# A change to a kernel

A Trainium2 kernel in raw Bass. Each change is traced through the code before it is run; then its result is given, and at the end why.

## The inputs

From the reference program:

~~~python
kernel_name = 'mk_hybrid_d4_jaxref_r8_be2e78'
~~~

The reference program's inputs, by name, type and shape:

~~~text
L0_attn_a_x: float32 [8, 256, 128]
L0_attn_a_in_proj_w: float32 [128, 512]
L0_attn_a_conv_w: float32 [256, 1, 4]
L0_attn_a_conv_b: float32 [256]
L0_attn_a_x_proj_w: float32 [256, 96]
L0_attn_a_dt_proj_w: float32 [64, 256]
L0_attn_a_dt_proj_b: float32 [256]
L0_attn_a_A_log: float32 [256, 16]
L0_attn_a_D: float32 [256]
L0_attn_a_out_proj_w: float32 [256, 128]
L0_attn_b_ln_g: float32 [128]
L0_attn_b_ln_b: float32 [128]
L0_attn_b_Wq: float32 [128, 128]
L0_attn_b_bq: float32 [128]
L0_attn_b_Wk: float32 [128, 128]
L0_attn_b_bk: float32 [128]
L0_attn_b_Wv: float32 [128, 128]
L0_attn_b_bv: float32 [128]
L0_ffn_gate_wi: float32 [128, 512]
L0_ffn_gate_bi: float32 [512]
L0_ffn_gate_wo: float32 [512, 128]
L0_ffn_gate_bo: float32 [128]
L0_ffn_exp_wi: float32 [8, 128, 512]
L0_ffn_exp_bi: float32 [8, 512]
L0_ffn_exp_wo: float32 [8, 512, 128]
L0_ffn_exp_bo: float32 [8, 128]
L1_attn_a_Wq: float32 [1024, 128]
L1_attn_a_bq: float32 [1024]
L1_attn_a_Wk: float32 [1024, 128]
L1_attn_a_bk: float32 [1024]
L1_attn_a_Wv: float32 [1024, 128]
L1_attn_a_bv: float32 [1024]
L1_attn_a_cqw: float32 [1024, 4]
L1_attn_a_cqb: float32 [1024]
L1_attn_a_ckw: float32 [1024, 4]
L1_attn_a_ckb: float32 [1024]
L1_attn_a_cvw: float32 [1024, 4]
L1_attn_a_cvb: float32 [1024]
L1_attn_a_Wo: float32 [128, 1024]
L1_attn_a_bo: float32 [128]
L1_attn_b_q_w: float32 [128, 128]
L1_attn_b_k_w: float32 [128, 128]
L1_attn_b_v_w: float32 [128, 128]
L1_attn_b_b_w: float32 [4, 128]
L1_attn_b_q_cw: float32 [128, 4]
L1_attn_b_k_cw: float32 [128, 4]
L1_attn_b_v_cw: float32 [128, 4]
L1_attn_b_fir_short_w: float32 [4, 32, 5]
L1_attn_b_fir_long_w: float32 [4, 32, 64]
L1_attn_b_mlp1_w: float32 [128, 144]
L1_attn_b_mlp1_b: float32 [128]
L1_attn_b_mlp2_w: float32 [4, 128]
L1_attn_b_mlp2_b: float32 [4]
L1_attn_b_logit_temp: float32 [1]
L1_attn_b_conv_res_logit: float32 [4]
L1_attn_b_norm_w: float32 [32]
L1_attn_b_o_w: float32 [128, 128]
L1_ffn_W_r: float32 [128, 128]
L1_ffn_W_k: float32 [128, 128]
L1_ffn_W_v: float32 [128, 128]
L1_ffn_mu_r: float32 [128]
L1_ffn_mu_k: float32 [128]
L2_attn_a_w_in: float32 [128, 256]
L2_attn_a_b_in: float32 [256]
L2_attn_a_w_gate: float32 [128, 256]
L2_attn_a_b_gate: float32 [256]
L2_attn_a_A: float32 [256, 16, 16]
L2_attn_a_B_ssm: float32 [256, 16]
L2_attn_a_C_ssm: float32 [256, 16]
L2_attn_a_w_out: float32 [256, 128]
L2_attn_a_b_out: float32 [128]
L2_attn_b_weight_qkv: float32 [128, 384]
L2_attn_b_out_w: float32 [128, 128]
L2_attn_b_out_b: float32 [128]
L2_ffn_W: float32 [128, 128]
L2_ffn_b: float32 [128]
L2_ffn_lora_down: float32 [4, 100]
L2_ffn_lora_up: float32 [50, 4]
L2_ffn_down_aux: float32 [100, 128]
L2_ffn_up_aux: float32 [128, 50]
L3_attn_a_W_q: float32 [128, 128]
L3_attn_a_b_q: float32 [128]
L3_attn_a_W_k: float32 [128, 128]
L3_attn_a_b_k: float32 [128]
L3_attn_a_W_v: float32 [128, 128]
L3_attn_a_b_v: float32 [128]
L3_attn_a_W_o: float32 [128, 128]
L3_attn_a_b_o: float32 [128]
L3_attn_b_w_qkv: float32 [384, 128]
L3_attn_b_w_out: float32 [128, 128]
L3_ffn_w1_w: float32 [512, 128]
L3_ffn_w1_s: float32 [512]
L3_ffn_w2_w: float32 [512, 128]
L3_ffn_w2_s: float32 [512]
L3_ffn_h1_w: float32 [512, 512]
L3_ffn_h1_s: float32 [512]
L3_ffn_h2_w: float32 [512, 512]
L3_ffn_h2_s: float32 [512]
L3_ffn_w3_w: float32 [128, 512]
L3_ffn_w3_s: float32 [128]
~~~

## The kernel

This version passes the check below. Parts that the changes do not touch are left out, as marked.

~~~python
from contextlib import ExitStack
import numpy as np
import concourse.bass as bass
from concourse import mybir
F32 = mybir.dt.float32
F16 = mybir.dt.float16
BF16 = mybir.dt.bfloat16
ALU = mybir.AluOpType
ACT = mybir.ActivationFunctionType
X = mybir.AxisListType.X
P = 128
BATCHES = 8
T = 256
SEQS = 2
TOK = SEQS * T
NT = TOK // P
PASSES = BATCHES // SEQS
TPS = T // P
# ... lines 19 to 34 left out
        self.lane, self.ins, self.at = lane, ins, at
    def then_inc(self, signal, by=1):
        self.lane.weave.raised(self.lane, signal, self.ins, by, self.at)
        return self
# ... lines 39 to 46 left out
        self.end = self.STRETCH
# ... lines 48 to 70 left out
        self.blocks = np.zeros((4, 4))
# ... lines 72 to 81 left out
class Lane:
# ... lines 83 to 89 left out
    def wait_ge(self, signal, n):
        return signal, n
    def sent(self, ins, cost, tail):
# ... lines 93 to 95 left out
    def array(self, ins, cost, narrow=False, rows=slice(0, 4), cols=slice(0, 4)):
# ... lines 97 to 99 left out
        end = begin + cost * slow
        if not narrow:
            e.clock.worked(begin, end)
        e.blocks[rows, cols] = end
# ... lines 104 to 106 left out
    def matmul(self, out, lhsT, rhs, **kw):
        n = columns(rhs)
        ins = self.real.matmul(out, lhsT, rhs, **kw)
        cost = max(n / 600, 0.223) if lhsT.dtype == F32 else max(n / 2400, 0.06)
        if "tile_position" not in kw:
            return self.array(ins, cost, n <= 4)
        r, c = kw["tile_position"]
        return self.array(ins, cost, n <= 4, slice(r // 32, (r + lhsT.shape[0] + 31) // 32),
                          slice(c // 32, (c + lhsT.shape[-1] + 31) // 32))
    def transpose(self, out, a, ident):
        return self.array(self.real.transpose(out, a, ident), 0.109)
    def activation(self, out, a, func, **kw):
        table = FUNCTION_SETS.get(func)
        if table is not None and table != self.engine.table:
            self.engine.table = table
            self.engine.free += 1.3
            if table is EXP_AND_LN:
                self.real.preload_act_table_set(EXP_AND_LN)
        return self.sent(self.real.activation(out, a, func, **kw), 0.13 + columns(out) / 1150, 0.14)
# ... lines 126 to 133 left out
    def tensor_tensor(self, out, a, b, op):
        return self.vector(self.real.tensor_tensor(out, a, b, op), columns(out), out, a, b)
# ... lines 136 to 143 left out
    def tensor_copy(self, out, a):
        return self.vector(self.real.tensor_copy(out, a), columns(out), out, a)
# ... lines 146 to 160 left out
class Weave:
# ... lines 162 to 211 left out
    def run(self):
# ... lines 213 to 228 left out
        left = [(l.engine.name, l.rank, l.asked[0].name, l.asked[1], len(l.asked[0].times))
# ... lines 230 to 232 left out
class Stream:
# ... lines 234 to 237 left out
    def ps(self, i):
        return self.m.ps[:, self.bank + i, :]
    def tiles(self, i):
        return self.ps(i).rearrange("p (t n) -> p t n", t=NT)
    def tiled(self, i, n):
        return self.m.ps[:, self.bank + i:self.bank + i + n, :]
class Arena:
    def __init__(self, m, first, size):
        self.m, self.at, self.end = m, first, first + size
    def place(self, shape, dt=F32, name="buf"):
        n = 1
        for d in shape[1:]:
            n *= d
        n *= 4 if dt == F32 else 2
        a = self.m.tensor(name, shape, dt, self.at)
        self.at += (n + 31) // 32 * 32
        assert self.at <= self.end, (name, self.at - self.end)
        return a
    def many(self, **shapes):
        return Named({k: self.place(*((s, F32) if not isinstance(s, tuple) else s), name=k)
                      for k, s in shapes.items()})
class Layer:
# ... lines 260 to 268 left out
    def past(self, lane, names=None):
        chosen = self.signals if names is None else [self.s[n] for n in names.split()]
        self.m.weave.retire(lane, chosen)
# ... lines 272 to 278 left out
def tile(a, t):
    return a[:, t * P:(t + 1) * P]
def tile_of(t):
    return slice(t * P, (t + 1) * P)
# ... lines 283 to 292 left out
def normalize(m, st, L, a, x, tok, moved, bank=0, gamma=None, beta=None, when=None, group=None):
    s = L.s
    b = a.many(stats=[P, NT, 6], moments=[P, NT, 2], shifted=[P, NT], rstd=[P, NT])
    before = st.xs
# ... lines 297 to 327 left out
    def scalar(act):
        yield from root(act)
        yield act.wait_ge(s.turned, NT)
        src = st.ps(bank) if len(moved.shape) == 2 else seqs(st.ps(bank))
# ... lines 332 to 337 left out
def mamba(m, st, x):
    w = m.w
    ED, N, RANK = 2, 16, 64
    L = Layer(m, NORM + "projected copied gated cleared convolved active low_made low_copied stepped pick thrice bc "
              "absolute decayed logged rectified delta rate dx b_spread c_spread c_copied blank decay drive state part "
              "added skipped output projected_out summed")
# ... lines 344 to 348 left out
    first, then = Arena(m, a.at, a.end - a.at), Arena(m, a.at, a.end - a.at)
    c_ = first.many(conv_in=[P, ED, SEQS, 3 + T], soft=[P, ED, TOK], low=[RANK, TOK], bc_rest=[96, TOK],
# ... lines 351 to 519 left out
    return L.run(PE=tensor, ACT=scalar, DVE=vector, POOL=pool)
SELU_ALPHA = 1.6732632423543772848170429916717
SELU_SCALE = 1.0507009873554804934193349852946
def experts(m, st, x):
# ... lines 524 to 527 left out
    RING = 3
    L = Layer(m, NORM + "up grown fell hidden down logits top both share weight scaled combined turned_w "
              "turned_copied bias summed")
# ... lines 531 to 637 left out
    return L.run(PE=tensor, ACT=scalar, DVE=vector)
def linear_attention(m, st, x):
    w = m.w
    H, D = 16, 8
    G = NT * H
    L = Layer(m, NORM + "inner_stats inner_moments inner_shifted inner_rstd inner_centred inner_turned inner_xT "
              "q k v k_bias k_inverse q_bias peak q_low q_exp total q_share kpeak k_exp k_share turned_k turned_q kt qt "
              "v_done mixed mix_done out summed")
# ... lines 646 to 654 left out
    heads = lambda q: q.rearrange("p t (h d) -> p (t h) d", d=D)
    spread = lambda q: q.unsqueeze(2).to_broadcast([P, G, D])
# ... lines 657 to 742 left out
    return L.run(PE=tensor, ACT=scalar, DVE=vector)
def windowed_attention(m, st, x):
    w = m.w
    CT, D = 8, 64
    WINDOW = 64
    NEAR = P + WINDOW
    KEYS = NEAR + P
    TURN = 64
    RING = 2
    L = Layer(m, NORM + "cleared projected copied begun convolved squared fill_q fill_k fill_v root_log root "
              "k_log k_root v_copied cosed sined rotated scaled scores exps mixed sum_log inverse normed out kept "
              "back biased summed")
# ... lines 755 to 757 left out
    b = a.many(conv_in=[P, 2, SEQS, 3 + T], conv=[P, 4, TOK], turned=[P, 2, TOK], qk=[P, 2, 2, TOK],
               square=[P, 2, TOK], k_inv=[P, 2, NT, 2], v=[P, 2, NT, P], probs=[P, RING, 2, KEYS],
# ... lines 760 to 771 left out
    def tensor(pe):
# ... lines 773 to 805 left out
        def score(u):
# ... lines 807 to 812 left out
            qs, ks = b.qk[:, g % 2, 0, :], b.qk[:, g % 2, 1, :]
            for j, h in enumerate(halves):
                pe.matmul(st.ps(2 + j)[:, 0:NEAR], ks[h, at:at + P], qs[h, at:at + NEAR], start=True, stop=False,
                          tile_position=(D * j, 0), skip_group_check=True)
# ... lines 817 to 819 left out
            for j in range(2):
                pe.matmul(st.ps(2 + j)[:, 0:KEYS], m.ident16[:, :], m.far[:, :], start=False, stop=True,
                          skip_group_check=True).then_inc(s.scores)
        def mix(u):
# ... lines 824 to 827 left out
            for bank, left in ((2, lambda t, h: v[:, TPS * q + t, h]), (3, lambda t, h: m.ones[:, :])):
                for j, h in enumerate(halves):
                    pe.matmul(st.ps(bank)[h, 0:NEAR], left(0, h), pr[:, j, 0:NEAR], start=True, stop=False,
                              tile_position=(0, D * j), skip_group_check=True)
                for j, h in enumerate(halves):
                    mm = pe.matmul(st.ps(bank)[h, P:T], left(1, h), pr[:, j, NEAR:KEYS], start=False, stop=True,
                                   tile_position=(0, D * j), skip_group_check=True)
# ... lines 835 to 841 left out
        for g in range(CT):
            more = g + 1 < CT
# ... lines 844 to 862 left out
    def scalar(act):
# ... lines 864 to 885 left out
        def square(g, r):
            k = 3 * g + r
            yield act.wait_ge(s.convolved, 3 * (k + 1))
            if g >= 1:
                yield act.wait_ge((s.scaled, s.fill_k)[r], g)
            act.activation(b.square[:, r, :], b.conv[:, place(k), :], ACT.Square).then_inc(s.squared)
# ... lines 892 to 909 left out
        def exps(u):
            g, q = part(u)
            yield act.wait_ge(s.k_root, g + 1)
            if u >= RING:
                yield act.wait_ge(s.mixed, u - RING + 1)
            for j in range(2):
                yield act.wait_ge(s.scores, 2 * u + j + 1)
                for i, (at, n) in enumerate(((0, NEAR), (NEAR, P))):
                    act.activation(b.probs[:, u % RING, j, at:at + n], st.ps(2 + j)[:, at:at + n], ACT.Exp,
                                   scale=b.k_inv[:, g % 2, TPS * q + i, j:j + 1]).then_inc(s.exps)
# ... lines 920 to 932 left out
        for g in range(CT):
            more = g + 1 < CT
# ... lines 935 to 950 left out
        act.activation(b.oT[:, 0, :], st.ps(0), ACT.Copy).then_inc(s.kept)
    def vector(ve):
# ... lines 953 to 978 left out
        def scale(g):
# ... lines 980 to 982 left out
            ve.tensor_tensor(qk, qk, b.square[:, 0, :], ALU.mult).then_inc(s.scaled)
# ... lines 984 to 996 left out
        for g in range(CT):
            more = g + 1 < CT
# ... lines 999 to 1022 left out
    def sync(sp):
        H = TURN // 2
        for g in range(CT):
            for r in range(2):
# ... lines 1027 to 1030 left out
                src, dst = b.conv[:, place(k), :], b.turned[:, r, :]
                for at in range(0, P, H):
                    to = at + H if at % TURN == 0 else at - H
                    sp.dma_start(dst[to:to + H, :], src[at:at + H, :]).then_inc(turns[r], 16)
    st.xs += 1
    return L.run(PE=tensor, ACT=scalar, DVE=vector, POOL=pool, SP=sync)
def channel_mix(m, st, x):
    w = m.w
    L = Layer(m, NORM + "cleared rest part mixed r k relued squared gated v y summed")
# ... lines 1040 to 1063 left out
    def tensor(pe):
# ... lines 1065 to 1072 left out
        yield pe.wait_ge(s.squared, 1)
# ... lines 1074 to 1076 left out
    def scalar(act):
# ... lines 1078 to 1081 left out
        act.activation(b.k[:, :], b.k[:, :], ACT.Square).then_inc(s.squared)
# ... lines 1083 to 1085 left out
    return L.run(PE=tensor, ACT=scalar, DVE=vector)
def delta_rule(m, st, x):
    w = m.w
    H, D, CH = 4, 32, 32
    LONG, SHORT = 64, 5
    PAD = LONG - 1
    PER = P // CH
    BY_PE, BY_VECTOR = 16, 30
    RING = 3
    LEVELS = 5
    S = 4
# ... lines 1097 to 1104 stand in the diff
    s = L.s
    a = Arena(m, st.first, st.size)
    n_ = normalize(m, st, L, a, x, st.tok[:, :, :], st.xT[:, :])
    xT = st.xT
    o = a.many(src=[P, 4, NT, P])
    mark = a.at
    b = a.many(v_in=[P, SEQS, PAD + T], long=[P, TOK], k=[P, NT, P], qn=[P, TOK], kn=[P, TOK], kbn=[P, TOK], beta=[P, G])
    first, then, last = (Arena(m, a.at, a.end - a.at) for _ in range(3))
# ... lines 1113 to 1131 stand in the diff
        yield pe.wait_ge(s.xT, 1)
        for r in range(3):
            pe.matmul(st.ps(r), tile(w.d_wqkv, r), xT[:, :], start=True, stop=True).then_inc(s.projected)
        for t in range(NT):
            mm = pe.matmul(st.ps(3)[:, H * t:H * t + H], tile(xT, t), w.d_wb, start=True, stop=True)
        mm.then_inc(s.beta_made)
        for r in range(2):
            yield pe.wait_ge(s.active, r + 1)
            for t in range(NT):
                mm = pe.transpose(st.tiles(r)[:, t, :], tile(c.conv[:, r, :], t), m.ident)
            mm.then_inc(s.turned_qk)
        yield pe.wait_ge(s.v_active, 1)
        for t in range(NT):
            at = PAD + (t % TPS) * P
            mm = pe.transpose(st.tiles(2)[:, t, :], b.v_in[:, t // TPS, at:at + P], m.ident)
        mm.then_inc(s.turned_v)
        yield pe.wait_ge(s.beta_open, 1)
        for i in range(BY_PE):
            yield pe.wait_ge(s.scaled, i + 1)
            pe.matmul(st.ps(3), c.scaled[:, i % RING, :], b.v_in[:, :, i:i + T], start=(i == 0),
                      stop=(i == BY_PE - 1)).then_inc(s.filtered)
            if i == BY_PE // 2:
                yield pe.wait_ge(s.taken, 2)
                yield pe.wait_ge(s.taken_v, 1)
                for r in range(3):
                    if r < 2:
                        yield pe.wait_ge(s.normed, r + 1)
                    else:
# ... lines 1160 to 1167 stand in the diff
        for t in range(NT):
            mm = pe.transpose(st.tiles(0)[:, t, :], tile(c.short, t), m.ident)
        mm.then_inc(s.turned_f)
        yield pe.wait_ge(s.taken_f, 1)
        yield pe.wait_ge(s.taken_again, 3)
# ... lines 1173 to 1236 stand in the diff
            for q in range(SEQS):
                at = q * T + i * CH
                yield pe.wait_ge(s.state, SEQS * i + q + 1)
                pe.matmul(st.ps(2 + q)[r, 256:256 + P], f.wT[:, at:at + CH], f.state[:, q, :], start=True, stop=True,
                          tile_position=(0, CH * (i % PER)), skip_group_check=True)
                pe.matmul(st.ps(2 + q)[r, P * (i // PER):P * (i // PER) + P], b.qn[:, at:at + CH], f.state[:, q, :],
                          start=True, stop=True, tile_position=(0, CH * (i % PER)), skip_group_check=True
                          ).then_inc(s.qs)
            for q in range(SEQS):
                t = q * TPS + i // PER
                yield pe.wait_ge(s.adj, SEQS * i + q + 1)
                if i == CHUNKS - 1:
                    continue
                pe.matmul(st.ps(q)[:, 0:P], b.k[r, t, :], f.adj[r, t, :], start=(i == 0), stop=True,
# ... lines 1251 to 1259 stand in the diff
        for r in range(3):
            yield act.wait_ge(s.projected, r + 1)
            act.activation(c.conv_in[:, r, :, 3:], seqs(st.ps(r)), ACT.Copy).then_inc(s.copied)
        yield act.wait_ge(s.cleared, 2)
        for r in range(3):
            yield act.wait_ge(s.convolved, 4 * (r + 1))
            if r < 2:
                act.activation(c.conv[:, r, :], c.conv[:, r, :], ACT.Silu).then_inc(s.active)
            else:
                act.activation(b.v_in[:, :, PAD:], seqs(c.conv[:, r, :]), ACT.Silu).then_inc(s.v_active)
        yield act.wait_ge(s.beta_made, 1)
        act.activation(b.beta[:, :], st.ps(3)[:, 0:G], ACT.Sigmoid).then_inc(s.beta_open)
        for r in range(2):
            yield act.wait_ge(s.turned_qk, r + 1)
            act.activation((c.q, b.k)[r][:, :, :], st.tiles(r), ACT.Copy).then_inc(s.taken)
        yield act.wait_ge(s.turned_v, 1)
        act.activation(o.src[:, 3, :, :], st.tiles(2), ACT.Copy).then_inc(s.taken_v)
        for r in range(2):
            yield act.wait_ge(s.taken, r + 1)
            act.activation(c.square[:, r, :, :], (c.q, b.k)[r][:, :, :], ACT.Square).then_inc(s.squared)
# ... lines 1280 to 1284 left out
        for i in range(BY_PE):
            if i >= RING:
                yield act.wait_ge(s.filtered, i - RING + 1)
            act.activation(c.scaled[:, i % RING, :], m.ident, ACT.Copy, scale=w.d_long[:, i:i + 1]
                           ).then_inc(s.scaled)
            if i == BY_PE // 2 + RING:
                for r, out in enumerate((b.qn, b.kn, b.kbn)):
                    yield act.wait_ge(s.turned_again, r + 1)
# ... lines 1293 to 1312 stand in the diff
        yield act.wait_ge(s.turned_f, 1)
        for k in range(LONG - BY_VECTOR):
            if k >= RING:
                yield act.wait_ge(s.long, k - RING + 1)
            act.activation(e.product[:, k % RING, :, :], b.v_in[:, :, BY_VECTOR + k:BY_VECTOR + k + T], ACT.Copy,
                           scale=w.d_long[:, BY_VECTOR + k:BY_VECTOR + k + 1]).then_inc(s.product)
    def vector(ve):
        yield from n_.vector(ve)
# ... lines 1321 to 1325 left out
        for r in range(3):
            yield ve.wait_ge(s.copied, r + 1)
# ... lines 1328 to 1332 left out
        yield ve.wait_ge(s.beta_open, 1)
        ve.tensor_scalar(b.beta[:, :], b.beta[:, :], 1e-6, None, ALU.max).then_inc(s.beta)
        for r in range(2):
            yield ve.wait_ge(s.squared, r + 1)
            ve.tensor_reduce(c.norm[:, G * r:G * r + G], grouped(c.square[:, r, :, :]), X, ALU.add).then_inc(s.sums)
        yield ve.wait_ge(s.v_active, 1)
        def fir(out, taps, n, signal, begin, end):
            step = Steps(signal)
            o_ = seqs(out)
            for i in range(begin, end):
                v_ = b.v_in[:, :, PAD - n + 1 + i:PAD - n + 1 + i + T]
                if i == begin:
                    yield step(ve.tensor_scalar(o_, v_, taps[:, i:i + 1], None, ALU.mult))
# ... lines 1346 to 1364 stand in the diff
        yield ve.wait_ge(s.kb, 1)
        yield ve.wait_ge(s.placed, 1)
# ... lines 1367 to 1405 stand in the diff
        for i in range(CHUNKS):
            r = slice(CH * (i % PER), CH * (i % PER) + CH)
            for q in range(SEQS):
                t = q * TPS + i // PER
                yield ve.wait_ge(s.qs, SEQS * i + q + 1)
                ve.tensor_tensor(grouped1(f.adj[r, t, :]), grouped1(e.y[r, t, 0, :]),
                                 grouped1(st.ps(2 + q)[r, 256:256 + P]), ALU.subtract).then_inc(s.adj)
            if i == CHUNKS - 1:
                continue
            for q in range(SEQS):
                yield ve.wait_ge(s.gain, SEQS * i + q + 1)
                ve.tensor_tensor(f.state[:, q, :], st.ps(q)[:, 0:P], w.heads32, ALU.mult).then_inc(s.state)
        yield ve.wait_ge(s.mixed, 1)
        yield ve.wait_ge(s.qs_kept, SEQS)
        ve.tensor_tensor(o.src[:, 2, :, :], f.qs[:, :, :], st.tiles(0), ALU.add).then_inc(s.out)
        yield from gate.vector(ve)
    def pool(po):
        yield from n_.pool(po)
        long = seqs(b.long[:, :])
        for k in range(LONG - BY_VECTOR):
            yield po.wait_ge(s.product, k + 1)
            if k:
                yield po.wait_ge(s.long, k)
            po.tensor_tensor(long, long, e.product[:, k % RING, :, :], ALU.add).then_inc(s.long)
    gate = gate_sources(m, st, x, L, o, Arena(m, mark, a.end - mark), H, D)
    st.xs += 1
    return L.run(PE=tensor, ACT=scalar, ACT_2=products, DVE=vector, POOL=pool)
def gate_sources(m, st, x, L, o, a, H, D):
    w = m.w
    s = L.s
    G = NT * H
    S = 4
# ... lines 1438 to 1441 left out
    src = o.src[:, :, :, :].rearrange("p s t (h d) -> p s (t h) d", d=D)
# ... lines 1443 to 1445 left out
    def vector(ve):
        yield ve.wait_ge(m.load["rows"], 16)
        yield ve.wait_ge(s.out, 1)
        yield ve.wait_ge(s.taken_f, 1)
        yield ve.wait_ge(s.long_kept, 1)
        mean = b.mean[:, :, :].rearrange("p s g -> p (s g)")
        ve.tensor_reduce(mean, groups_, X, ALU.add).then_inc(s.mean)
        ve.tensor_reduce(stat(2), src, X, ALU.add, apply_absolute_value=True).then_inc(s.size)
# ... lines 1454 to 1459 left out
        ve.tensor_tensor(all_(b.centred[:, :, :, :]), groups_,
                         mean.unsqueeze(2).to_broadcast([P, S * G, D]), ALU.subtract).then_inc(s.middled)
        yield ve.wait_ge(s.sq0, 1)
        ve.tensor_reduce(stat(3), b.square[:, :, :, :], X, ALU.add).then_inc(s.l2_in)
# ... lines 1464 to 1468 left out
        ve.tensor_tensor(b.logit[:, :, :], st.ps(0)[:, 0:G * S].rearrange("p (g s) -> p g s", s=S),
                         w.mlp2_b.unsqueeze(1).to_broadcast([P, G, S]), ALU.add).then_inc(s.logit)
# ... lines 1471 to 1489 left out
        yield step(ve.tensor_tensor(residual, residual, m.keep[:, :].unsqueeze(1).to_broadcast([P, NT, H]), ALU.add))
        for k in range(S):
            ve.tensor_tensor(b.centred[:, k, :, :], src[:, k, :, :],
                             b.logit[:, :, k].unsqueeze(2).to_broadcast([P, G, D]), ALU.mult).then_inc(s.product_s)
# ... lines 1494 to 1502 left out
        ve.tensor_scalar(b.sq[:, :], b.sq[:, :], 1.0 / D, 1e-5, ALU.mult, ALU.add).then_inc(s.orms)
        yield ve.wait_ge(s.oroot, 2)
        step = Steps(s.normed_o)
        yield step(ve.tensor_tensor(b.mixed[:, :, :], b.mixed[:, :, :],
                                    b.rms[:, :].unsqueeze(2).to_broadcast([P, G, D]), ALU.mult))
        ve.tensor_tensor(b.mixed[:, :, :], b.mixed[:, :, :], w.norm_w.unsqueeze(1).to_broadcast([P, G, D]),
                         ALU.mult).then_inc(s.normed_o)
        yield ve.wait_ge(s.out_o, 1)
# ... lines 1511 to 1516 stand in the diff
        yield act.wait_ge(s.l2_in, 1)
        act.activation(stat(3), stat(3), ACT.Sqrt).then_inc(s.l2)
        yield act.wait_ge(s.stat_turned, 1)
        act.activation(b.statT[:, :], st.ps(0)[0:H * S * S, :], ACT.Copy).then_inc(s.stat_copied)
        for h in range(H):
            yield act.wait_ge(s.up, h + 1)
            act.activation(hidden[:, h, :], st.ps((h + 1) % 4), ACT.Gelu_apprx_tanh, bias=w.mlp1_b
                           ).then_inc(s.hidden)
# ... lines 1525 to 1533 left out
        act.activation(b.oT[:, :], st.ps(1), ACT.Copy).then_inc(s.ocopied)
# ... lines 1535 to 1571 left out
CH = 2 * P
def ready(m):
    w = m.w
    L = Layer(m, "")
# ... lines 1576 to 1593 left out
    return L.run(DVE=vector, ACT=scalar)
def prepare(m, a):
    w = m.w
    CT, N, S = 2, 16, 16
    PART, PARTS = 4, 4
    L = Layer(m, "step ahead stored zeros")
    s = L.s
    b = a.many(filter=[P, CT, T], power=[P, 2, CT, N, N], ahead=[P, CT, S, N], back=[P, CT, S, N],
               product=[P, S, N, N], terms=[P, CT, N, N])
    A = w.s_A.rearrange("p (c n k) -> p c n k", c=CT, n=N)
    def vector(ve):
        yield ve.wait_ge(m.load["l2p"], 16)
        step = Steps(s.step)
        src = A
        for i in range(4):
# ... lines 1609 to 1616 left out
            src = b.power[:, i % 2, :, :, :]
# ... lines 1618 to 1631 left out
        ve.memset(b.product[:, 0, :, :], 0.0).then_inc(s.zeros)
# ... lines 1633 to 1650 left out
    return L.run(DVE=vector, POOL=pool, SP=sync)
# ... lines 1652 to 1654 left out
def project_channels(m, st, x, k):
    w = m.w
    L = Layer(m, NORM + "flipped kept_back u gate u_kept logit gated")
# ... lines 1658 to 1665 left out
    half = lambda bank: st.ps(bank).rearrange("p (h c) -> p h c", h=TPS)
# ... lines 1667 to 1683 left out
    def scalar(act):
        yield from n_.scalar(act)
        yield act.wait_ge(s.flipped, 1)
        act.activation(b.back[:, :], st.ps(1), ACT.Copy).then_inc(s.kept_back)
# ... lines 1688 to 1691 left out
    def vector(ve):
        yield from n_.vector(ve)
        yield ve.wait_ge(m.load["rows"], 16)
        for q in range(SEQS):
            yield ve.wait_ge(s.gate, q + 1)
            ve.tensor_tensor(b.logit[:, q, :, :], half(2 + q), bias(1), ALU.add).then_inc(s.logit)
        yield ve.wait_ge(*m.channels_free)
        for q in range(SEQS):
            yield ve.wait_ge(s.u, q + 1)
            ve.tensor_tensor(cells(o.u, q), half(q), bias(0), ALU.add).then_inc(m.us)
    return L.run(PE=tensor, ACT=scalar, DVE=vector)
def state_space(m, st, every):
    w = m.w
    L = Layer(m, "used gated turned kept out biased")
# ... lines 1706 to 1709 left out
    WIDE = 24
# ... lines 1711 to 1713 left out
    before = st.xs
# ... lines 1715 to 1766 left out
    def vector(ve):
# ... lines 1768 to 1771 left out
        for k in range(BANKS):
            end = min(WIDE * (k + 1), CH)
# ... lines 1774 to 1782 left out
    return L.run(SP=sync, PE=tensor, ACT=scalar, DVE=vector)
def widen(m):
    w = m.w
    RANK, DD, UD = 4, 100, 50
    L = Layer(m, "low low_kept")
    s = L.s
    low = m.low
    ps = lambda k: m.ps[:, k, :]
# ... lines 1791 to 1808 left out
    return L.run(PE=tensor, ACT=scalar, DVE=vector)
def low_rank_linear(m, st, x):
    L = Layer(m, NORM + "out biased summed")
# ... lines 1812 to 1829 left out
    return L.run(PE=tensor, ACT=n_.scalar, DVE=vector)
# ... lines 1831 to 1834 left out
    L = Layer(m, NORM + "x16 made low part whole q_scaled scores peak exps inverse share turned_p turned_kept "
              "y y_kept out biased summed")
# ... lines 1837 to 1937 left out
    return L.run(PE=tensor, ACT=scalar, DVE=vector)
# ... lines 1939 to 1942 left out
def small_heads(m, st, x, w_qkv, w_out, bias, out_bias, rotary, group):
    H, D, W = 16, 8, 32
# ... lines 1945 to 1947 left out
    KEYS = P + T
    L = Layer(m, NORM + "projected kept blank placed rotated v turned_k k_kept turned_q q_kept scores peak top turned_t "
              "t_kept scores_t exps mixed mixed_kept oturned inverse normed yturned okept out biased")
# ... lines 1951 to 1955 left out
    first, then = Arena(m, a.at, a.end - a.at), Arena(m, a.at, a.end - a.at)
# ... lines 1957 to 1961 left out
    def tensor(pe):
# ... lines 1963 to 1982 left out
        for u in range(UNITS):
# ... lines 1984 to 1987 left out
            for j in range(HG):
                r = slice(W * j, W * j + W)
                pe.matmul(st.ps(j)[:, 0:P], b.qT[r, g, at:at + P], b.kT[r, g, at:at + P], start=True, stop=False,
                          tile_position=(W * j, 0), skip_group_check=True)
# ... lines 1992 to 2008 left out
        for u in range(UNITS):
# ... lines 2010 to 2013 left out
            for j in range(HG):
                r = slice(W * j, W * j + W)
                pe.matmul(st.ps(j)[:, 0:T], b.kT[r, g, at:at + P], b.qT[r, g, at:at + T], start=True, stop=False,
                          tile_position=(W * j, 0), skip_group_check=True)
# ... lines 2018 to 2033 left out
            for j in range(HG):
                mm = pe.matmul(st.ps(0)[W * j:W * j + W, P:T], b.wide_v[:, TPS * q + 1, HG * g + j, :],
                               pr[:, j, T:KEYS], start=False, stop=True, tile_position=(0, W * j),
                               skip_group_check=True)
# ... lines 2038 to 2089 left out
    def vector(ve):
# ... lines 2091 to 2099 left out
        wide = (b.wide_q, c.wide_k)
# ... lines 2101 to 2117 left out
        else:
            heads = c.qkv[:, :, :].rearrange("p t (h d) -> p t h d", d=D)
# ... lines 2120 to 2151 left out
    return L.run(PE=tensor, ACT=scalar, DVE=vector, POOL=pool)
# ... lines 2153 to 2155 left out
    L = Layer(m, NORM + "one two silu first h1 second h2 third out y")
# ... lines 2157 to 2171 left out
        for weights, src, ready, made, k in ((w.g_h1, b.a, s.first, s.h1, 0), (w.g_h2, b.b, s.second, s.h2, 1)):
# ... lines 2173 to 2195 left out
        for k, (src, made, done) in enumerate(((b.b, s.h1, s.second), (b.c, s.h2, s.third))):
# ... lines 2197 to 2213 left out
    return L.run(PE=tensor, ACT=scalar, DVE=vector)
# ... lines 2215 to 2219 left out
RING_SIZE = SLOTS * WINDOWS * T * 4
# ... lines 2221 to 2233 left out
        at = 0
# ... lines 2235 to 2245 left out
        m.ps = ctx.enter_context(nc.psum_tensor("ps", [P, 8, BANK], F32))
        m.lags = nc.dram_tensor("lags", [2 * P, LAGS], F32, kind="Internal").ap()
        build(m)
def build(m):
# ... lines 2250 to 2253 left out
    block = low.at
# ... lines 2255 to 2272 left out
    m.ident, m.heads8, m.tiny_q = m.w.ident, m.w.heads8, m.w.tiny_q
    m.ident16, m.after, m.far, m.ones = keep.ident16, keep.after, keep.far, keep.ones
    m.low, m.wide, m.w16, m.cool, m.keep = keep.low, keep.wide, keep.w16, keep.cool, keep.keep
# ... lines 2276 to 2284 left out
    A = Stream(m, "a", 0, first_a, size)
    B = Stream(m, "b", 4, first_b, size)
    for st, pair in ((A, keep.stream_a), (B, keep.stream_b)):
        st.two, st.xT = pair, pair[:, 1, :]
        st.tok = pair[:, 0, :].rearrange("p (t n) -> p t n", t=NT)
# ... lines 2290 to 2292 left out
    for st in streams:
        st.windowed = 0
        st.turns, st.turned, st.x_in = [Signal(f"{st.name}_turn_{r}") for r in range(2)], 0, x_in
# ... lines 2296 to 2306 left out
    for st, pairs in ((A, (0, 2)), (B, (1, 3))):
# ... lines 2308 to 2310 left out
    for st in streams:
# ... lines 2312 to 2314 left out
    half = RING_SIZE // 2 // 32 * 32
# ... lines 2316 to 2318 left out
    for st, pairs in ((A, (0, 2)), (B, (1, 3))):
        st.late_size = st.size
# ... lines 2321 to 2323 left out
    def first_loads(sp):
        order = ("const", "masks", "l0a", "rows", "ffn", "l0b", "l1a", "l1f", "l1b")
        for group in order:
            src = m.a[group]
            if group == "rows":
                src = src.to_broadcast([P, src.shape[1]])
            sp.dma_start(held[group][:, :], src).then_inc(m.load[group], 16)
# ... lines 2331 to 2334 left out
        for st in streams:
# ... lines 2336 to 2349 left out
    def constants(po):
# ... lines 2351 to 2355 left out
        po.tensor_copy(m.ident16[:, :], m.ident).then_inc(m.made_16)
# ... lines 2357 to 2361 left out
    for rank, st in enumerate(streams):
# ... lines 2363 to 2374 left out
def hide(hidden):
    import numpy as _np
    return _np.where(hidden, -1e30, 0.0).astype(_np.float32)
def groups(v):
    import numpy as _np
    col = lambda a: chunks(a.reshape(-1, 1))
    g = {}
    eye = _np.eye(128, dtype=_np.float32)
    g["const"] = {"ident": eye, "flip": eye[::-1].copy(),
                  "heads8": _np.kron(_np.eye(16, dtype=_np.float32), _np.ones((8, 8), _np.float32))}
    at = _np.arange(128)
    rates = (1.0 / 10000.0 ** (_np.arange(0, 64, 2, dtype=_np.float32) / _np.float32(64))).astype(_np.float32)
    angle = (_np.arange(256, dtype=_np.float32)[None, :] * rates[at % 32][:, None]).astype(_np.float64)
    turn = _np.where(at % 64 < 32, -1.0, 1.0)
    near = _np.arange(192)[None, :] - at[:, None]
    far = hide((near < 0) | (near >= 64))
    g["const"].update({
        "heads64": _np.kron(_np.eye(2, dtype=_np.float32), _np.ones((64, 64), _np.float32)),
        "cosine": _np.cos(angle).astype(_np.float32), "sine": (turn[:, None] * _np.sin(angle)).astype(_np.float32),
        "tiny": _np.full((128, 1), 1e-12, _np.float32),
        "tiny_q": _np.full((128, 1), 64e-12, _np.float32)})
    chunk = at // 32
# ... lines 2397 to 2405 stand in the diff
    g["const"].update({
        "rope": _np.concatenate([_np.cos(angle), _np.sin(angle)], axis=1).astype(_np.float32)})
    g["masks"] = {"after": hide(at[None, :] > at[:, None]), "far": _np.concatenate([far, far[:, 0:128]], axis=1)}
    n = "L0_attn_a_"
    g["l0a"] = {"in_proj": v[n + "in_proj_w"], "conv_w": chunks(v[n + "conv_w"][:, 0, :]),
                "conv_b": col(v[n + "conv_b"]), "x_proj": chunks(v[n + "x_proj_w"]),
                "dt_proj": v[n + "dt_proj_w"], "dt_bias": col(v[n + "dt_proj_b"]), "A_log": chunks(v[n + "A_log"]),
                "D": col(v[n + "D"]), "out_proj": chunks(v[n + "out_proj_w"])}
# ... lines 2414 to 2417 left out
    g["ffn"] = {"ffn_wi": wi, "ffn_wo": chunks(wo), "ffn_bi": col(bi), "exp_bo": v[n + "exp_bo"]}
    n = "L0_attn_b_"
    g["l0b"] = {"ln_g": col(v[n + "ln_g"]), "ln_b": col(v[n + "ln_b"]), "l0_wq": v[n + "Wq"].T,
                "l0_wk": v[n + "Wk"].T, "l0_wv": v[n + "Wv"].T, "l0_bk": col(v[n + "bk"])}
# ... lines 2422 to 2424 left out
    g["l1a"] = {"l1_wqkv": _np.concatenate([v[n + "Wq"].T, v[n + "Wk"].T, v[n + "Wv"].T], axis=1),
                "l1_bqkv": col(_np.concatenate([v[n + "bq"], v[n + "bk"], v[n + "bv"]])), "l1_taps": chunks(taps),
# ... lines 2427 to 2503 left out
~~~

## The check

Each version is built for the chip and then run in the instruction-level simulator with its race detector on. The run must end, and the outputs must be finite and agree with the reference within bounds. A version can fail by a data race, a semaphore race, a deadlock, NaN or inf, wrong values, a read of memory that it has not written, or a refusal by the build. The simulator fills memory that was never written with NaN and refuses most reads of bytes that still belong to an earlier tile. The race detector takes semaphore waits and drains, with what follows from them, as order. Queue order serves between TensorE's matmuls and transposes, except in the row-tile case below; on another engine it does not order a compute instruction's write after an earlier compute instruction's read, whatever the distance. It also counts as data races, when nothing orders them, two engines on one PSUM bank and 32-partition quadrant, reads included; two matmuls from different row tiles of one tiling mode into one bank and quadrant; and two Pool instructions in which different Q7 cores both read or both write the same 16 partitions, the cores being counted from each operand's start partition. A wait on an engine's compute instruction covers its earlier compute instructions. Most reads of SBUF or PSUM bytes last written under another tensor's name are refused, padding included.

## Change 1, to the kernel above

~~~diff
--- before.py
+++ after.py
@@ -1097,8 +1097,8 @@
     G = NT * H
     L = Layer(m, NORM + "projected copied cleared convolved active v_active beta_made beta_open beta shorts longs scaled "
               "filtered turned_qk turned_v taken taken_v squared sums shifted_n root normed kb turned_again taken_again "
-              "turned_f taken_f placed low_kept high_kept mix applied added squaredT squaredT_kept squared_n squared_kept "
-              "product long attended mix_kept "
+              "turned_f taken_f placed placed_k masked mix applied added squares squares_kept "
+              "product long "
               "w_turned long_turned long_kept wT_kept ws adj qs gain state mixed qs_kept out "
               "mean mean_kept size sq0 middled sq1 l2_in l2 var stat_turned stat_copied up hidden "
               "down logit low exps floored product_s mix_s osq orms oroot normed_o oturned ocopied out_o summed")
@@ -1113,19 +1113,24 @@
     c = first.many(conv_in=[P, 3, SEQS, 3 + T], conv=[P, 3, TOK], square=[P, 2, NT, P], q=[P, NT, P],
                    scaled=[P, RING, P], norm=[P, 2 * G], shifted=[P, 2 * G], root=[P, 2 * G])
     c.short = c.conv[:, 2, :]
-    e = then.many(y=[P, NT, 2, P])
+    e = then.many(y_even=[P, G, 2 * D])
     mark_y = then.at
-    e.update(then.many(yn=[P, 2, H, 2 * D + P], nT=[P, 2, H, P], product=[P, RING, SEQS, T]))
-    last = Arena(m, mark_y, a.end - mark_y)
-    f = last.many(mixT=[P, NT, H, P], wT=[P, TOK], adj=[P, NT, P], state=[P, SEQS, P],
-                  qs=[P, NT, P])
+    e.update(then.many(y_odd=[P, G, 2 * D]))
+    mark_n = then.at
+    e.update(then.many(n_even=[P, NT, 2, P], n_odd=[P, NT, 2, P], product=[P, RING, SEQS, T]))
+    e.update(Arena(m, mark_y, a.end - mark_y).many(y=[P, NT, 2, P]))
+    e.update(Arena(m, mark_n + 4352, a.end - mark_n - 4352).many(kb=[P, NT, P]))
+    f = Arena(m, mark_n, a.end - mark_n).many(wT=[P, TOK], adj=[P, NT, P], state=[P, SEQS, P], qs=[P, NT, P])
+    y, n = (e.y_even, e.y_odd), (e.n_even, e.n_odd)
+    mixT = b.kbn[:, :].rearrange("p (t n) -> p t n", t=NT)
     grouped = lambda q: q.rearrange("p t (h d) -> p (t h) d", d=D)
     grouped1 = lambda q: q.rearrange("p (h d) -> p h d", d=D)
-    spread = lambda q: q.unsqueeze(1).to_broadcast([P, H, P])
-    split = lambda q: q.rearrange("p w (h d) -> p w h d", d=D)
-    ends = split(st.ps(3)[:, 0:2 * P].rearrange("p (w n) -> p w n", w=2))
-    in_order = lambda q: q.rearrange("p h (w d) -> p w h d", w=2)
-    heads_in = lambda col, n: st.tiled(0, H)[:, :, col:col + n]
+    beta = b.beta[:, :].unsqueeze(2).to_broadcast([P, G, D])
+    of_pair = lambda q: slice(TPS * q, TPS * q + TPS)
+    by_head = lambda q: q.rearrange("p t (h c) -> p t h c", h=H)
+    by_bank = lambda k: st.tiled(0, H)[:, :, P * k:P * k + P].rearrange("p h (t c) -> p t h c", t=NT)
+    mask = lambda q: q.unsqueeze(1).unsqueeze(1).to_broadcast([P, NT, H, CH])
+    block = lambda k: slice(CH * k, CH * k + CH)
     def tensor(pe):
         yield from n_.tensor(pe)
         yield pe.wait_ge(m.load["l1b"], 16)
@@ -1160,8 +1165,7 @@
                         yield pe.wait_ge(s.kb, 1)
                         yield pe.wait_ge(s.placed, 1)
                     for t in range(NT):
-                        tokens = (c.q[:, t, :], b.k[:, t, :], e.y[:, t, 1, :])[r]
-                        mm = pe.transpose(st.tiles(r)[:, t, :], tokens, m.ident)
+                        mm = pe.transpose(st.tiles(r)[:, t, :], (c.q, b.k, e.kb)[r][:, t, :], m.ident)
                     mm.then_inc(s.turned_again)
         yield pe.wait_ge(s.shorts, SHORT)
         yield pe.wait_ge(s.taken_again, 1)
@@ -1173,64 +1177,46 @@
         yield pe.wait_ge(s.longs, BY_VECTOR - BY_PE + 1)
         L.past(pe, "projected beta_made turned turned_v filtered turned_again turned_f")
         for t in range(NT):
-            if t:
-                yield pe.wait_ge(s.added, LEVELS * t)
-                yield pe.wait_ge(s.squaredT_kept, (LEVELS - 1) * t)
-            for k, (left, right) in enumerate(((b.kbn, b.kn), (b.kn, b.kbn))):
+            for k, (left, right) in enumerate(((b.kbn, b.kn), (b.kn, b.kbn), (b.kn, b.qn))):
+                for c_ in range(PER):
+                    at = slice(P * t + CH * c_, P * t + CH * c_ + CH)
+                    for h in range(H):
+                        r = slice(D * h, D * h + D)
+                        mm = pe.matmul(st.ps(h)[block(c_), P * k + CH * t:P * k + CH * t + CH], left[r, at], right[r, at],
+                                       start=True, stop=True, tile_position=(D * h, CH * c_), skip_group_check=True)
+        mm.then_inc(s.mix)
+        def blocks(q, out, left, right):
+            for t in range(TPS * q, TPS * q + TPS):
                 for h in range(H):
-                    r = slice(D * h, D * h + D)
-                    mm = pe.matmul(st.ps(h)[:, k * P:(k + 1) * P], left[r, tile_of(t)], right[r, tile_of(t)],
-                                   start=(k == 0), stop=True, tile_position=(D * h, 0), skip_group_check=True)
-            mm.then_inc(s.mix)
-            for i in range(LEVELS):
-                k = LEVELS * t + i
-                more = i < LEVELS - 2
+                    for c_ in range(PER):
+                        mm = pe.matmul(out(t - TPS * q, h)[block(c_), :], left(t, h)[block(c_), :],
+                                       right(t, h)[block(c_), :], start=True, stop=True,
+                                       tile_position=(CH * c_, CH * c_), skip_group_check=True)
+            return mm
+        for i in range(LEVELS):
+            y_, n_of = y[i % 2], lambda k: lambda t, h: n[i % 2][:, t, k, block(h)]
+            for q in range(SEQS):
+                square = lambda k: lambda t, h: st.tiles(2 * q + 1)[:, 2 * t + k, block(h)]
                 if i == 0:
                     yield pe.wait_ge(s.placed, 1)
-                    yield pe.wait_ge(s.kb, 1)
-                    yield pe.wait_ge(s.low_kept, t + 1)
-                    yield pe.wait_ge(s.high_kept, t + 1)
+                    yield pe.wait_ge(s.placed_k, 1)
+                    yield pe.wait_ge(s.masked, 3)
                 else:
-                    yield pe.wait_ge(s.squaredT_kept, (LEVELS - 1) * t + i)
-                    yield pe.wait_ge(s.added, k)
-                    if i < LEVELS - 1:
-                        yield pe.wait_ge(s.squared_kept, (LEVELS - 2) * t + i)
-                yn, nT = e.yn[:, i % 2, :, :], e.nT[:, i % 2, :, :]
-                wide = 2 * D + P if more else 2 * D
-                for h in range(H):
-                    out = st.ps(h // 2)[:, (h % 2) * 192:(h % 2) * 192 + wide]
-                    if i == 0:
-                        pe.matmul(ends[:, :, h, :], nT[:, h, :], split(e.y[:, t, :, :])[:, :, h, :], start=True, stop=True)
-                        mm = pe.matmul(out[:, 2 * D:], nT[:, h, :], yn[:, h, 2 * D:], start=True, stop=True)
-                    elif i < LEVELS - 1:
-                        mm = pe.matmul(out, nT[:, h, :], yn[:, h, 0:wide], start=True, stop=True)
-                    else:
-                        mm = pe.matmul(ends[:, :, h, :], nT[:, h, :], yn[:, h, 0:wide].rearrange("p (w d) -> p w d", w=2),
-                                       start=True, stop=True)
-                mm.then_inc(s.applied)
+                    yield pe.wait_ge(s.squares_kept, SEQS * (i - 1) + q + 1)
+                if i < LEVELS - 2:
+                    blocks(q, square(0), n_of(1), n_of(0))
                 if i < LEVELS - 1:
-                    for h in range(H):
-                        mm = pe.matmul(st.tiles(2)[:, h, :], yn[:, h, 2 * D:2 * D + P], nT[:, h, :],
-                                       start=True, stop=True)
-                    mm.then_inc(s.squaredT)
-        yield pe.wait_ge(s.added, LEVELS * NT)
-        yield pe.wait_ge(s.squaredT_kept, (LEVELS - 1) * NT)
-        for t in range(NT):
-            for h in range(H):
-                r = slice(D * h, D * h + D)
-                mm = pe.matmul(st.tiles(h)[:, t, :], b.kn[r, tile_of(t)], b.qn[r, tile_of(t)],
-                               start=True, stop=True, tile_position=(D * h, 0))
-        mm.then_inc(s.attended)
-        yield pe.wait_ge(s.mix_kept, H)
-        for t in range(NT):
-            mm = pe.transpose(st.tiles(0)[:, t, :], e.y[:, t, 1, :], m.ident)
+                    blocks(q, square(1), n_of(0), n_of(1)).then_inc(s.squares)
+                if i:
+                    yield pe.wait_ge(s.added, SEQS * (i - 1) + q + 1)
+                blocks(q, lambda t, h: st.ps(2 * q)[:, 2 * D * (H * t + h):2 * D * (H * t + h + 1)], n_of(1),
+                       lambda t, h: y_[:, H * t + h, :]).then_inc(s.applied)
+        yield pe.wait_ge(s.added, LEVELS * SEQS)
+        yield pe.wait_ge(s.squares_kept, (LEVELS - 1) * SEQS)
+        for t in range(NT):
+            mm = pe.transpose(st.tiles(1)[:, t, :], e.y[:, t, 1, :], m.ident)
         mm.then_inc(s.w_turned)
-        yield pe.wait_ge(s.long, LONG - BY_VECTOR)
-        for t in range(NT):
-            mm = pe.transpose(st.tiles(1)[:, t, :], tile(b.long, t), m.ident)
-        mm.then_inc(s.long_turned)
         yield pe.wait_ge(s.wT_kept, 1)
-        yield pe.wait_ge(s.long_kept, 1)
         CHUNKS = T // CH
         for i in range(CHUNKS):
             r = slice(CH * (i % PER), CH * (i % PER) + CH)
@@ -1251,9 +1237,16 @@
                           tile_position=(CH * (i % PER), 0), skip_group_check=True).then_inc(s.gain)
         for t in range(NT):
             for h in range(H):
-                mm = pe.matmul(st.tiles(0)[:, t, D * h:D * h + D], f.mixT[:, t, h, :],
-                               f.adj[:, t, D * h:D * h + D], start=True, stop=True)
+                for c_ in range(PER):
+                    mm = pe.matmul(st.tiles(0)[block(c_), t, block(h)], mixT[block(c_), t, block(h)],
+                                   f.adj[block(c_), t, block(h)], start=True, stop=True,
+                                   tile_position=(CH * c_, CH * c_), skip_group_check=True)
         mm.then_inc(s.mixed)
+        yield pe.wait_ge(s.long, LONG - BY_VECTOR)
+        for t in range(NT):
+            mm = pe.transpose(st.tiles(1)[:, t, :], tile(b.long, t), m.ident)
+        mm.then_inc(s.long_turned)
+        yield pe.wait_ge(s.long_kept, 1)
         yield from gate.tensor(pe)
     def scalar(act):
         yield from n_.scalar(act)
@@ -1293,20 +1286,25 @@
                     act.activation(out[:, :], st.ps(r), ACT.Copy).then_inc(s.taken_again)
         yield act.wait_ge(s.turned_f, 1)
         act.activation(o.src[:, 0, :, :], st.tiles(0), ACT.Copy).then_inc(s.taken_f)
-        L.past(act, "copied active v_active beta_open taken taken_v squared scaled taken_again taken_f")
-        for t in range(NT):
-            for i in range(LEVELS - 1):
-                yield act.wait_ge(s.squaredT, (LEVELS - 1) * t + i + 1)
-                act.activation(e.nT[:, (i + 1) % 2, :, :], st.tiles(2), ACT.Copy).then_inc(s.squaredT_kept)
+        yield act.wait_ge(s.kb, 1)
+        act.activation(y[0][:, :, D:2 * D], grouped(e.kb[:, :, :]), ACT.Copy).then_inc(s.placed_k)
+        L.past(act, "copied active v_active beta_open taken taken_v squared scaled taken_again taken_f placed_k")
+        for i in range(LEVELS - 1):
+            k = 0 if i < LEVELS - 2 else 1
+            for q in range(SEQS):
+                yield act.wait_ge(s.squares, SEQS * i + q + 1)
+                act.activation(n[(i + 1) % 2][:, of_pair(q), k:, :],
+                               st.ps(2 * q + 1).rearrange("p (t k c) -> p t k c", t=TPS, k=2)[:, :, k:, :], ACT.Copy
+                               ).then_inc(s.squares_kept)
         yield act.wait_ge(s.w_turned, 1)
-        act.activation(f.wT[:, :], st.ps(0), ACT.Copy).then_inc(s.wT_kept)
-        yield act.wait_ge(s.long_turned, 1)
-        act.activation(o.src[:, 1, :, :], st.tiles(1), ACT.Copy).then_inc(s.long_kept)
+        act.activation(f.wT[:, :], st.ps(1), ACT.Copy).then_inc(s.wT_kept)
         yield act.wait_ge(s.qs, SEQS * (T // CH))
         yield act.wait_ge(s.adj, SEQS * (T // CH))
         for q in range(SEQS):
             act.activation(f.qs[:, q * TPS:(q + 1) * TPS, :], st.tiles(2 + q)[:, 0:TPS, :], ACT.Copy
                            ).then_inc(s.qs_kept)
+        yield act.wait_ge(s.long_turned, 1)
+        act.activation(o.src[:, 1, :, :], st.tiles(1), ACT.Copy).then_inc(s.long_kept)
         yield from gate.scalar(act)
     def products(act):
         yield act.wait_ge(s.longs, BY_VECTOR - BY_PE + 1)
@@ -1346,19 +1344,16 @@
                 else:
                     yield step(ve.scalar_tensor_tensor(o_, v_, taps[:, i:i + 1], o_, ALU.mult, ALU.add))
         yield from fir(c.short, w.d_short, SHORT, s.shorts, 0, SHORT)
-        placed = lambda k: e.y[:, :, k, :].rearrange("p t (h d) -> p t h d", d=D)
-        by_head = lambda q: q.rearrange("p t (h d) -> p t h d", d=D)
-        beta = b.beta[:, :].rearrange("p (t h) -> p t h", h=H).unsqueeze(3).to_broadcast([P, NT, H, D])
         yield ve.wait_ge(s.beta, 1)
         yield ve.wait_ge(s.turned_v, 1)
-        ve.tensor_tensor(placed(0), by_head(st.tiles(2)), beta, ALU.mult).then_inc(s.placed)
+        ve.tensor_tensor(y[0][:, :, 0:D], grouped(st.tiles(2)), beta, ALU.mult).then_inc(s.placed)
         yield ve.wait_ge(s.root, 1)
         for r in range(2):
             qk = grouped((c.q, b.k)[r][:, :, :])
             ve.tensor_tensor(qk, qk, c.root[:, G * r:G * r + G].unsqueeze(2).to_broadcast([P, G, D]), ALU.mult
                              ).then_inc(s.normed)
         yield ve.wait_ge(s.normed, 2)
-        ve.tensor_tensor(placed(1), by_head(b.k[:, :, :]), beta, ALU.mult).then_inc(s.kb)
+        ve.tensor_tensor(grouped(e.kb[:, :, :]), grouped(b.k[:, :, :]), beta, ALU.mult).then_inc(s.kb)
         yield from fir(b.long[:, :], w.d_long, LONG, s.longs, BY_PE, BY_VECTOR)
         yield ve.wait_ge(s.filtered, BY_PE)
         ve.tensor_tensor(b.long[:, :], b.long[:, :], st.ps(3), ALU.add).then_inc(s.longs)
@@ -1367,39 +1362,30 @@
         yield ve.wait_ge(s.turned_f, 1)
         yield ve.wait_ge(s.turned_again, 3)
         L.past(ve, "cleared convolved beta sums shorts normed kb longs")
-        for t in range(NT):
-            if t:
-                yield ve.wait_ge(s.applied, LEVELS * t)
-                yield ve.wait_ge(s.added, LEVELS * t)
-                yield ve.wait_ge(s.squaredT, (LEVELS - 1) * t)
-            yield ve.wait_ge(s.mix, t + 1)
-            ve.tensor_tensor(e.yn[:, 0, :, 2 * D:], heads_in(0, P), spread(w.minus_low), ALU.mult).then_inc(s.low_kept)
-            ve.tensor_tensor(e.nT[:, 0, :, :], heads_in(P, P), spread(w.minus_high), ALU.mult).then_inc(s.high_kept)
-            for i in range(LEVELS):
-                k = LEVELS * t + i
-                yield ve.wait_ge(s.applied, k + 1)
-                if i:
-                    yield ve.wait_ge(s.added, k)
-                two = st.tiled(0, 2)[:, :, 0:384].rearrange("p b (h n) -> p b h n", h=2)
-                half = lambda q: q.rearrange("p (b h) n -> p b h n", b=2)
-                src, dst = e.yn[:, i % 2, :, 0:2 * D], e.yn[:, (i + 1) % 2, :, 0:2 * D]
-                if i < LEVELS - 2:
-                    if i >= 1:
-                        yield ve.wait_ge(s.squaredT, (LEVELS - 1) * t + i)
-                    ve.tensor_copy(half(e.yn[:, (i + 1) % 2, :, 2 * D:]), two[:, :, :, 2 * D:]).then_inc(s.squared_kept)
+        yield ve.wait_ge(s.mix, 1)
+        for k, (out, kept) in enumerate(((by_head(n[0][:, :, 0, :]), w.minus_low), (by_head(n[0][:, :, 1, :]), w.minus_high),
+                                         (by_head(mixT), w.upto))):
+            ve.tensor_tensor(out, by_bank(k), mask(kept), ALU.mult).then_inc(s.masked)
+        for i in range(LEVELS):
+            for q in range(SEQS):
+                yield ve.wait_ge(s.applied, SEQS * i + q + 1)
                 if i == 0:
-                    ve.tensor_tensor(in_order(dst), split(e.y[:, t, :, :]), ends, ALU.add).then_inc(s.added)
-                elif i < LEVELS - 1:
-                    ve.tensor_tensor(half(dst), half(src), two[:, :, :, 0:2 * D], ALU.add).then_inc(s.added)
+                    yield ve.wait_ge(s.placed, 1)
+                    yield ve.wait_ge(s.placed_k, 1)
                 else:
-                    ve.tensor_tensor(split(e.y[:, t, :, :]), in_order(src), ends, ALU.add).then_inc(s.added)
-        yield ve.wait_ge(s.added, LEVELS * NT)
-        L.past(ve, "placed low_kept high_kept squared_kept added")
-        yield ve.wait_ge(s.long, LONG - BY_VECTOR)
-        yield ve.wait_ge(s.attended, 1)
-        for h in range(H):
-            ve.tensor_tensor(f.mixT[:, :, h, :], st.tiles(h), w.upto.unsqueeze(1).to_broadcast([P, NT, P]), ALU.mult
-                             ).then_inc(s.mix_kept)
+                    yield ve.wait_ge(s.added, SEQS * (i - 1) + q + 1)
+                of = slice(G // 2 * q, G // 2 * q + G // 2)
+                src, out = y[i % 2][:, of, :], st.ps(2 * q).rearrange("p (g d) -> p g d", d=2 * D)
+                if i < LEVELS - 1:
+                    ve.tensor_tensor(y[(i + 1) % 2][:, of, :], src, out, ALU.add).then_inc(s.added)
+                else:
+                    for t in range(TPS):
+                        heads = lambda a_: a_[:, H * t:H * t + H, :].rearrange("p h (w d) -> p w h d", w=2)
+                        sent = ve.tensor_tensor(e.y[:, TPS * q + t, :, :].rearrange("p w (h d) -> p w h d", d=D),
+                                                heads(src), heads(out), ALU.add)
+                    sent.then_inc(s.added)
+        yield ve.wait_ge(s.added, LEVELS * SEQS)
+        L.past(ve, "placed masked added")
         for q in range(SEQS):
             ve.memset(f.state[:, q, :], 0.0).then_inc(s.state)
         CHUNKS = T // CH
@@ -1511,6 +1497,7 @@
         ve.tensor_tensor(x, x, st.tiles(2), ALU.add).then_inc(st.x_done)
     def scalar(act):
         yield act.wait_ge(s.out, 1)
+        yield act.wait_ge(s.long_kept, 1)
         act.activation(b.square[:, :, :, :], src, ACT.Square).then_inc(s.sq0)
         yield act.wait_ge(s.middled, 1)
         act.activation(b.centred[:, :, :, :], b.centred[:, :, :, :], ACT.Square).then_inc(s.sq1)
@@ -2397,9 +2384,9 @@
     same = chunk[:, None] == chunk[None, :]
     g["const"].update({
         "heads32": same.astype(_np.float32),
-        "minus_low": -(same & (at[:, None] > at[None, :])).astype(_np.float32),
-        "minus_high": -(same & (at[:, None] < at[None, :])).astype(_np.float32),
-        "upto": (same & (at[:, None] <= at[None, :])).astype(_np.float32)})
+        "minus_low": -(at[:, None] % 32 > at[None, 0:32]).astype(_np.float32),
+        "minus_high": -(at[:, None] % 32 < at[None, 0:32]).astype(_np.float32),
+        "upto": (at[:, None] % 32 <= at[None, 0:32]).astype(_np.float32)})
     theta = (1.0 / 10000.0 ** (_np.arange(4, dtype=_np.float32) / _np.float32(4))).astype(_np.float32)
     times = (_np.arange(4)[None, :] % 2 * 128 + at[:, None]).astype(_np.float32)
     angle = (times[:, :, None] * theta[None, None, :]).astype(_np.float64).reshape(128, 16)
~~~

### Trace

1. Diff by hunk.
 - Signals: `placed_k masked squares squares_kept` replace the low/high/squaredT/attended/mix_kept names.
 - Arenas: `y_even`, `y_odd`, `n_even`, `n_odd`, `product`, aliases `y` and `kb`, `f` at `mark_n`, and `mixT` as a view of `b.kbn`.
 - PE: `turned_again` reads `e.kb`; mix becomes 32x32 blocks in banks 0-3; five levels run per pair q (squares in bank 2q+1, applied in bank 2q); `w_turned` goes to bank 1; `mixed` is blocked; `long_turned` moves to the end.
 - ACT: `placed_k`, `squares_kept`, wT from bank 1, `long_kept` last.
 - DVE: placed/kb targets, three masks, the level adds, no `s.long` wait.
 - Gate scalar waits `long_kept`. Masks shrink to [128, 32].

2. Layout, in bytes from the shared start. `then`: y_even 0-4096, y_odd 4096-8192, n_even 8192-12288, n_odd 12288-16384, product 16384-22528. Alias y is 4096-8192, exactly y_odd. kb is 12544-14592, inside n_odd. f: wT 8192-10240, adj to 12288, state to 13312, qs to 15360. `first`: conv_in 0-6240, conv 6240-12384 (short from 10336), square 12384-16480, q to 18528, scaled to 20064, then the small ones to 20448. The old product ended at 20480, so the arena grows by 2048 B. Its limit is in left-out lines; the growth is small.

3. Does kb destroy live `first` data? It starts above short's end (12384) and lies in square. DVE is square's reader, through `s.sums`; the kb write follows `ve.wait_ge(s.normed, 2)`, a wait on later DVE instructions that covers those reads. ACT's square writes were met by `s.squared`. Closed.

4. Product over square's tail, q and scaled: `products` first waits for `s.longs` 15 and `turned_f`. PE's reads of q and scaled precede `turned_f`; DVE's reads of square and root precede `longs`. Closed.

5. Mix. For h, c_, t, k the output is `st.ps(h)[block(c_), 128k+32t...]` with `tile_position=(32h, 32c_)`. Row tile h writes only bank h, so two row tiles never share a bank. All columns 0-383 of all quadrants are written, and `by_bank(k)` reads exactly those. Earlier ACT and DVE reads of banks 0-3 are closed by `taken_f`, `taken_again` 3 and `longs` 15. The mask view is [P, 4, 4, 32], like the output.
 Algebra: k=0 gives kb_a·k_b, masked a>b and negated: N. k=1 gives its transpose under a<b. k=2 gives k_s·q_t under s<=t. The constants `at % 32 > at[0:32]` match; the attribute call binds before the minus, so -1.0 results.

6. Does writing mixT over kbn race with PE's mix reads? `yield ve.wait_ge(s.mix, 1)` precedes, and the increment is on the last mix matmul. The tensor name stays kbn. Closed.

7. Level algebra. `blocks` computes left^T right. applied: (N^T)^T y = N y. square(0): (N^T)^T N = N². square(1): N^T N^T. Levels 0-4 apply N, N², N⁴, N⁸, N¹⁶, enough for strictly lower 32x32. At i=3 only square(1) is made, ACT copies only `k:`=1, and i=4 reads only `n_of(1)`. Closed.

8. Row tiles in `blocks`: tile (32c, 32c) writes quadrant c, so different row tiles meet in one bank but never in one quadrant. The listed race needs both. Closed.

9. Counts.
 - i=0, q=0: PE waits placed, placed_k, masked 3; squares becomes 1, applied 1. ACT takes squares 1 and gives kept 1; DVE takes applied 1 and gives added 1.
 - i=2, q=1: PE waits kept 4 and added 4.
 - i=4, q=1: kept 8, added 8; applied becomes 10. ACT raises kept 4×2=8 and DVE added 5×2=10, matching the final waits.
 No wait points forward in a cycle: placed_k needs taken_f and kb, both reachable before it.

10. Ring reuse. ACT writes n[1] over kb at i=0: ACT's own kb read is `placed_k`, which PE waited for before raising `squares`; PE's transposes of kb are earlier. At i=1 ACT writes n[0] after squares(1,q), which follows PE's applied(0,q) reads. DVE rewrites a y half after applied(i,q) and its own added(i-1,q), covering both PE's and DVE's earlier reads. Bank 2q is rewritten only after added(i-1,q), bank 2q+1 only after kept(i-1,q).

11. Last add into `e.y` over y_odd. t=2q, 2q+1 cover bytes 2048q to 2048q+2048, the same half as y_odd's 8 groups. DVE waits for added 7+q, and applied 9+q covers PE's i=3 reads. All of e.y is written under its own name before the transposes. The increment is on the second instruction of the pair, and a wait covers earlier ones.

12. f over n: ACT writes wT after `w_turned`, behind all PE reads. The state memset over n_odd follows added 10, while PE's last n_odd reads precede applied 8. adj and qs come later still. Product bytes are disjoint, so dropping `ve.wait_ge(s.long, ...)` exposes nothing.

13. Bank users after the levels. w_turned writes bank 1 after kept 8; the gains write it after `wT_kept`. At i=7 PE waited state 15 and 16 (2+7×2=16), so DVE has finished reading banks 0 and 1. `mixed` writes bank 0 with row tile c in quadrant c; the long transposes write bank 1. ACT reads bank 1 only after `long_turned`. gate.tensor starts after `long_kept`, covering ACT's bank 2/3 reads.

14. Gate memory begins at `mark`, over v_in and long. Gate DVE waits `long_kept`; gate ACT waits `out` and now `long_kept`. That signal follows `long_turned`, hence `long` 34 and all Pool reads. src[1] is also covered for ACT's Square and for the DVE reductions.

15. `L.past(ve, ... kb ...)` may precede ACT's new kb wait. Does it clear too soon? The body of `retire` is left out. The passing code waits for `taken_f` in gate.vector, and for kb on PE, after the textual past, so a later wait elsewhere is evidently allowed for. placed_k has the same pattern. This stays a small residue.

16. Local names: the local `CH`=32, `block`, `y` and `n` resolve by closure; `fir`'s `n` is its own parameter. The matmul operands start at matching 32-row positions.

17. Weighing: no fault follows from the printed lines. The riskiest new access is ACT's n_odd write over kb, closed by `pe.wait_ge(s.placed_k, 1)` before `squares`. What remains is the 2 KiB growth and the hidden retire logic. The forecast is a pass.

Verdict before the run: it passes the check (chance of passing: 86 in 100).

### Result

The version passed the check.

## Why change 1 passed

A near version failed with a data race:

~~~text
RaceCondition: Single-core race (core 0)
READ(src_135_183) without proper synchronization with prior op WRITE(src_135_183) which is Activation instruction #901, but this READ is only synchronized with Activation instructions through #900.
Prior Instruction I-11519 : ACT Activation wait:S[sem_77]>=86 out=[dt.float32@src_135_183_set+512:[[2048, 128], [1, 512]]] in=[dt.float32@ps_set+512:[[4096, 128], [1, 512]], 0, 1, 0] func=ActivationFunctionType.Copy  update:S[sem_102]++1
[cut]
~~~

From that version to this one:

~~~diff
--- before.py
+++ after.py
@@ -1498,4 +1498,5 @@
     def scalar(act):
         yield act.wait_ge(s.out, 1)
+        yield act.wait_ge(s.long_kept, 1)
         act.activation(b.square[:, :, :, :], src, ACT.Square).then_inc(s.sq0)
         yield act.wait_ge(s.middled, 1)
~~~

The riskiest spot is the first Square of the gate on ScalarE. `act.activation(b.square[:, :, :, :], src, ACT.Square)` reads all four slots of `o.src`. The change moves the ACT copy into slot 1, `act.activation(o.src[:, 1, :, :], st.tiles(1), ACT.Copy).then_inc(s.long_kept)`, behind the two `qs_kept` copies. `s.out` comes from a DVE add that waits for `s.mixed`, which PE raises before the long transposes, and for `ve.wait_ge(s.qs_kept, SEQS)`, so it covers ACT through the second `qs_kept` copy and not the later one. The added `yield act.wait_ge(s.long_kept, 1)` covers that.

The near version lacks only this line. Its message names the prior write: out `src` at offset 512 (slot 1), in `ps` at offset 512 (bank 1), a Copy, with the read synchronized only through #900 while the write is #901. The reader is cut from the message; likely it is this Square, as it is the statement behind the added wait.

Before the change the slot 1 copy preceded the `qs_kept` copies, so the wait on `s.out` covered it: a wait on an engine's compute instruction covers its earlier compute instructions.

The deciding rule comes from the check and the message: queue order on ScalarE does not order this read after the write. The Trainium skill's VectorE page points the same way, since it reports a ScalarE accumulator output read stale as the next op's `scale`, and says the compiler treats a same-engine read-after-write as needing a semaphore.

On a chip. No chip run of this version is shown, and a pass in the simulator leaves that open.

The trace in hindsight. Step 14 decided it: `gate ACT waits `out` and now `long_kept`` and "src[1] is also covered for ACT's Square". It did not say why `out` had been enough before, namely that the slot 1 copy stood ahead of the `qs_kept` copies. Step 17 ranked the `n_odd` write over `kb` as riskiest, and the near version shows the gate wait mattered as well. Recounted: `then` ends at 22528 against the old 20480, `long` 34, `longs` 15, `applied` 10, `added` 10, `squares_kept` 8, `state` 16. Steps 2 and 15 rested on left-out lines (the arena limit and `retire`); the pass settles both for this build and check.

To carry over. When a copy is moved later on ScalarE, list every reader of its destination, including readers on ScalarE itself, and check whether the semaphore they wait on still comes after that copy.
